# A change to a kernel

A Trainium2 kernel in raw Bass. Each change is traced through the code before it is run; then its result is given, and at the end why.

## The inputs

From the reference program:

~~~python
kernel_name = 'mk_xattn_ffn_d1_seqx_r8_02cea0'
~~~

The reference program's inputs, by name, type and shape:

~~~text
x: float32 [32, 56, 128]
ctx_1024: float32 [32, 1500, 128]
L0_xattn_Wq: float32 [128, 128]
L0_xattn_bq: float32 [128]
L0_xattn_Wk: float32 [128, 128]
L0_xattn_bk: float32 [128]
L0_xattn_Wv: float32 [128, 128]
L0_xattn_bv: float32 [128]
L0_ffn_Wq: float32 [16, 64, 128]
L0_ffn_Wk: float32 [16, 64, 128]
L0_ffn_Wv: float32 [8, 64, 128]
L0_ffn_Ws: float32 [16, 8, 128]
L0_ffn_Wd: float32 [16, 8, 128]
L0_ffn_Wo: float32 [8, 128, 64]
~~~

## The kernel

This version passes the check below. Parts that the changes do not touch are left out, as marked.

~~~python
from contextlib import ExitStack
import concourse.bass as bass
from concourse import mybir
F32 = mybir.dt.float32
F16 = mybir.dt.float16
BF16 = mybir.dt.bfloat16
ALU = mybir.AluOpType
ACT = mybir.ActivationFunctionType
AX = mybir.AxisListType
P = 128
BANK = 512
def xattn_ffn(
# ... lines 13 to 26 left out
    fwo: bass.AP,
    out: bass.AP,
):
    B, S, C = x.shape
    L = ctx.shape[1]
    H, DH, _ = fwq.shape
    E = fwv.shape[0]
    assert C == P and S == 56 and H == 16 and DH == 64 and E == 8
    NP = B // 2
    SLOT = 64
    HALF = S // 2
    TK = -(-L // P)
    RPP = L // P
    REST = L - RPP * P
    DUP = P - REST
    EPS = 1e-5
    SCALE = float(DH) ** -0.5
    HG = H // 4
# ... lines 45 to 51 stand in the diff
    with es:
        def sb(name, shape, dt=F32):
            return es.enter_context(nc.sbuf_tensor(name, shape, dt))
        def sem(name):
            return es.enter_context(nc.semaphore(name))
        ps = es.enter_context(nc.psum_tensor("ps", [P, 8, BANK], F32))
        ident = sb("ident", [P, P])
        ident16 = sb("ident16", [P, P], F16)
        diag_q = sb("diag_q", [P, S])
# ... lines 61 to 67 stand in the diff
        y_all = sb("y_all", [P, NP * C])
        bv_all = sb("bv_all", [P, C])
        bq_col = sb("bq_col", [P, 1])
        bk_col = sb("bk_col", [P, 1])
        st_ve = sb("st_ve", [P, NP])
# ... lines 73 to 80 left out
        qT = sb("qT", [P, B, SLOT])
        qk_all = sb("qk_all", [P, 2, B * S], F16)
# ... lines 83 to 86 left out
        ctxf_all = sb("ctxf_all", [P, 4 * TK * C])
        ctxf = [ctxf_all[:, TK * C * k:TK * C * (k + 1)] for k in range(4)]
        nat = [sb(f"nat{k}", [P, 2, TK * C], F16) for k in range(4)]
        ctxT = [sb(f"ctxT{b}", [P, 2 * TK * P], F16) for b in range(2)]
        qk_cur = [sb(f"qk_cur{s}", [P, 2, 2 * S], F16) for s in range(2)]
        tmax = sb("tmax", [P, 2, SLOT])
# ... lines 93 to 96 left out
        p16 = sb("p16", [P, 2, TK, 2, SLOT], F16)
        rden = sb("rden", [P, 1])
        aoT = sb("aoT", [P, 2, SLOT])
        bst = sb("bst", [P, 6])
        bst_all = sb("bst_all", [P, NP, 6])
        mv_all = sb("mv_all", [P, NP * 2])
        mv_cur = sb("mv_cur", [P, 2])
        x2_cur = sb("x2_cur", [P, C])
        fwq_nat = sb("fwq_nat", [P, H // 2, C])
        fwk_nat = sb("fwk_nat", [P, H // 2, C])
# ... lines 107 to 117 stand in the diff
        z = xn1T[:, :].rearrange("p (h n) -> p h n", h=H)
        g_sb = sb("g_sb", [P, 32, E])
        th = sb("th", [P, NQ * HG, E])
        sg = sb("sg", [P, NQ * HG, E])
        m1 = sb("m1", [P, 32])
        eq1 = sb("eq1", [P, 32, E], F16)
        r1 = sb("r1", [P, 32, E], F16)
        s1 = sb("s1", [P, 32], F16)
        oh1 = sb("oh1", [P, 32, E], F16)
        g2 = sb("g2", [P, 32, E])
        m2 = sb("m2", [P, 32])
        eq2 = sb("eq2", [P, 32, E], F16)
        r2 = sb("r2", [P, 32, E], F16)
        s2 = sb("s2", [P, 32], F16)
# ... lines 132 to 156 stand in the diff
        d_ctx = [sem(f"d_ctx{k}") for k in range(4)]
        d_out = sem("d_out")
        c_zero = sem("c_zero")
        c_id = sem("c_id")
        c_dve = sem("c_dve")
# ... lines 162 to 173 left out
        fp_act = sem("fp_act")
        fp_dve = sem("fp_dve")
        f_xh = sem("f_xh")
        f_xl = sem("f_xl")
# ... lines 178 to 205 left out
        mvd = sem("mvd")
# ... lines 207 to 212 left out
        f_xnT = sem("f_xnT")
        f_xnTe = sem("f_xnTe")
        f_g = sem("f_g")
        f_ge = sem("f_ge")
        f_th = sem("f_th")
        f_pj = sem("f_pj")
        f_pje = sem("f_pje")
# ... lines 220 to 222 left out
        f_z2e = sem("f_z2e")
        f_s = sem("f_s")
# ... lines 225 to 227 left out
        f_rs = sem("f_rs")
        f_ri = sem("f_ri")
        f_top = sem("f_top")
        f_mo = sem("f_mo")
        f_sg = sem("f_sg")
        f_mix = sem("f_mix")
# ... lines 234 to 240 stand in the diff
        f_et = sem("f_et")
        f_ete = sem("f_ete")
        f_vt = sem("f_vt")
        f_vte = sem("f_vte")
        f_vv = sem("f_vv")
        f_vve = sem("f_vve")
        f_pv = sem("f_pv")
        f_nrm = sem("f_nrm")
        f_ahi = sem("f_ahi")
        f_alo = sem("f_alo")
        f_a = sem("f_a")
        f_ae = sem("f_ae")
# ... lines 253 to 255 left out
        def after(eng, s, value):
            if not isinstance(value, int) or value > 0:
                eng.wait_ge(s, value)
# ... lines 259 to 263 left out
        def _(sp):
            sp.wait_ge(c_zero, 1)
            for b in range(2):
                sp.dma_start(x_all[SLOT * b:SLOT * b + S, :].rearrange("t (p c) -> t p c", c=C), x_v[b]).then_inc(d_x, 16)
            for dst, src in ((wq_nat[:, :], wq), (wk_nat[:, :], wk), (wv_nat[:, :], wv),
                             (bq_col[:, :], bq.rearrange("(d o) -> d o", o=1)), (bk_col[:, :], bk.rearrange("(d o) -> d o", o=1)),
                             (bv_all[:, :], bv.rearrange("(o d) -> o d", o=1).broadcast_to((P, C)))):
# ... lines 271 to 276 left out
                load(k, k)
            for dst, src in (
                (fwq_nat[:, :, :], fwq.rearrange("(k h) d c -> (h d) k c", h=2)),
                (fwk_nat[:, :, :], fwk.rearrange("(k h) d c -> (h d) k c", h=2)),
# ... lines 281 to 288 stand in the diff
                for k in range(4):
                    n = 4 * i + k
                    after(sp, nathi, n - 3)
                    after(sp, natlo, n - 3)
# ... lines 293 to 300 left out
            with sp.Fori(1, NP // 2) as i:
                loads(i)
            with sp.Fori(0, NP) as i:
                after(sp, f_y, i + 1)
                for b in range(2):
                    sp.dma_start(out.rearrange("n t c -> (n t) c")[bass.ds(i * (2 * S) + b * S, S), :],
                                 y_all[SLOT * b:SLOT * b + S, bass.ds(i * C, C)]).then_inc(d_out, 16)
            sp.wait_ge(d_out, 32 * NP)
        @block.gpsimd
        def _(pool):
            pool.memset(x_all[:, :], 0.0).then_inc(c_zero, 1)
            pool.memset(ident[:, :], 0.0).then_inc(c_id, 1)
            pool.wait_ge(c_id, 1)
            pool.affine_select(out=ident[:, :], in_=ident[:, :], compare_op=ALU.not_equal, fill=1.0, base=0,
                               pattern=[[-1, P]], channel_multiplier=1).then_inc(c_id, 1)
            pool.memset(qT[:, :, :], 0.0).then_inc(c_zero, 1)
            pool.memset(tmax[:, :, :], 0.0).then_inc(c_zero, 1)
            pool.memset(p16[:, 0, :, :, :], 1.0).then_inc(c_zero, 1)
            pool.memset(p16[:, 1, :, :, :], 0.0).then_inc(c_zero, 1)
            pool.memset(aoT[:, :, :], 0.0).then_inc(c_zero, 1)
            pool.memset(rows_of[:, :, :], 0.0).then_inc(c_zero, 1)
            pool.memset(ones16[:, :], 1.0).then_inc(c_zero, 1)
            pool.wait_ge(c_zero, 8)
            for b in range(2):
                pool.memset(rows_of[SLOT * b:SLOT * b + SLOT, b, :], -1.0).then_inc(c_zero, 1)
            pool.wait_ge(c_zero, 10)
            for e in range(E):
                pool.memset(rank[:, :, e], float(E - e)).then_inc(c_zero, 1)
            pool.memset(e_sb[:, :, :, :], 0.0).then_inc(c_zero, 1)
# ... lines 330 to 336 stand in the diff
            def low_probs(n, b, pair):
                after(pool, expd, 2 * n + 2)
                after(pool, dend, pair)
                pool.tensor_tensor(p16[:, 1, :, b, 0:S], pf[b][:, :, :], p16[:, 0, :, b, 0:S], ALU.subtract).then_inc(plo, 1)
# ... lines 341 to 362 left out
            pool.tensor_tensor(x2_all[:, :].rearrange("p (n c) -> p n c", c=C), y_all[:, :].rearrange("p (n c) -> p n c", c=C),
                               bkq[:, 0:C].unsqueeze(1).broadcast_to((P, NP, C)), ALU.mult).then_inc(xbk, 1)
            low_rows(0, 0)
            low_rows(1, 1)
            pool.wait_ge(su_dve, NG)
            queries(0, 0)
            steps(0)
            with pool.Fori(1, NP // 2 - 1) as i:
# ... lines 371 to 413 stand in the diff
            act.copy(wqT[:, :], ps[:, 0, 0:P])
            act.copy(wvT[:, :], ps[:, 0, P:2 * P]).then_inc(su_act, 1)
            for g in range(NG):
                act.wait_ge(ln_var, g + 1)
                act.sqrt(st_std[:, 4 * g:4 * g + 4], st_ve[:, 4 * g:4 * g + 4]).then_inc(ln_sqrt, 1)
            for g in range(NG):
                act.wait_ge(su_pe, 2 + g)
                act.copy(xn1T[:, GW * g:GW * (g + 1)].rearrange("p (n t) -> p n t", t=S),
                         ps[:, (5, 6, 7, 0)[g], :].rearrange("p (n t) -> p n t", t=SLOT)[:, :, 0:S]).then_inc(su_act, 1)
            act.wait_ge(c_zero, 2)
# ... lines 424 to 427 left out
            for g in range(NG):
                act.wait_ge(su_pe, 2 + 2 * NG + g)
                act.copy(qk_all[:, 0, GW * g:GW * (g + 1)], ps[:, (5, 6, 7, 0)[g], 0:GW]).then_inc(su_act, 1)
            def split_hi(n, k, turn):
                act.wait_ge(d_ctx[k], 48 * (turn + 1))
                after(act, pvd, n - 3)
                act.copy(nat[k][:, 0, :], ctxf[k][:, :]).then_inc(nathi, 1)
            def t_evac(n, b):
                after(act, tfull, 3 * n + 2)
                after(act, st_done, n - 1)
                act.copy(ctxT[b][:, 8 * P:16 * P], ps[:, (3 * b + 1) % 2, :].bitcast(F16)).then_inc(tev_a, 1)
# ... lines 439 to 461 left out
            t_evac(1, 1)
            act.wait_ge(c_zero, 5)
            steps(0)
            with act.Fori(1, NP // 2 - 1) as i:
# ... lines 466 to 479 stand in the diff
                for a in range(2):
                    last = act.copy(mT_v[:, h2, a, :, :], ps[:, 4 * h2 + a, :].rearrange("p (k c) -> p k c", c=C))
                last.then_inc(fp_act, 1)
            act.wait_ge(l2a, 1)
            act.sqrt(st_std[:, :], st_ve[:, :]).then_inc(l2b, 1)
            def xnT_evac(i):
# ... lines 486 to 494 stand in the diff
                act.copy(g_sb[:, :, :].rearrange("p (g q n) e -> p q g (n e)", g=2, q=NQ),
                         ps[:, 2, 0:2 * P].rearrange("p (q g m) -> p q g m", q=NQ, g=2)).then_inc(f_ge, 1)
                act.wait_ge(f_ge, i + 1)
                after(act, f_sg, i)
                act.activation(th[:, :, :], g_sb[:, 0:16, :], ACT.Tanh, scale=0.5).then_inc(f_th, 1)
            def iteration(i, front=True, back=True, nxt=True):
                if back:
                    after(act, f_vt, i)
                    after(act, f_vv, i - 1)
                    act.mul(vT[:, :, :, 0:S].rearrange("p h b t -> p b t h"),
                            ps[:, 6:8, 0:8 * S].rearrange("p b (t h) -> p b t h", h=8), 1.0 / (MIX_UP * PJ_UP)).then_inc(f_vte, 1)
                if front:
# ... lines 507 to 537 stand in the diff
                    after(act, f_rs, i)
                    act.activation(e_sb[:, :, :, 0:S].rearrange("p k b j -> p b k j"),
                                   ssub[:, :, :].rearrange("p (b k) j -> p b k j", b=2), ACT.Exp).then_inc(f_e, 1)
                if nxt:
# ... lines 542 to 552 stand in the diff
            iteration(1)
            with act.Fori(2, NP - 1) as i:
                iteration(i)
            iteration(NP - 1, nxt=False)
            iteration(NP, front=False, nxt=False)
        @block.vector
        def _(dve):
            v3 = lambda t: t[:, :].rearrange("p (n c) -> p n c", c=C)
            dve.wait_ge(c_id, 2)
            dve.tensor_copy(ident16[:, :], ident[:, :]).then_inc(c_dve, 1)
            for b in range(2):
                dve.tensor_copy(diag_q[SLOT * b:SLOT * b + SLOT, :], ident[SLOT * b:SLOT * b + SLOT, SLOT * b:SLOT * b + S]).then_inc(c_dve, 1)
            dve.wait_ge(d_w, 16 * NW)
            dve.tensor_copy(bk_rep[:, :], bk_col[:, 0:1].broadcast_to((P, C))).then_inc(c_bk, 1)
            dve.wait_ge(d_x, 32)
            def ln_stats(g):
# ... lines 569 to 576 left out
                dve.tensor_scalar(st_ve[:, 4 * g:4 * g + 4], mv_all[:, :].rearrange("p (n k) -> p n k", k=2)[:, 4 * g:4 * g + 4, 1],
                                  EPS, None, ALU.add).then_inc(ln_var, 1)
            def ln_apply(g):
# ... lines 580 to 582 left out
                for n in range(4 * g, 4 * g + 4):
                    last = dve.tensor_scalar(y_all[:, C * n:C * n + C], x_all[:, C * n:C * n + C], mv_all[:, 2 * n:2 * n + 1],
                                             st_rstd[:, n:n + 1], ALU.subtract, ALU.mult)
# ... lines 586 to 592 left out
                ln_apply(g)
            dve.wait_ge(ln_x, NG)
            dve.tensor_tensor(v3(x_all), v3(x_all), bv_all[:, :].unsqueeze(1).broadcast_to((P, NP, C)), ALU.add).then_inc(c_xbv, 1)
            for q in range(4):
# ... lines 597 to 603 stand in the diff
                                  qk_all[:, 0, GW * g:GW * (g + 1)], ALU.subtract).then_inc(su_dve, 1)
            def split_lo(n, k):
                after(dve, nathi, n + 1)
                dve.tensor_tensor(nat[k][:, 1, 0:7 * C], ctxf[k][:, 0:7 * C], nat[k][:, 0, 0:7 * C],
                                  ALU.subtract).then_inc(natlo, 1)
            def t_evac(n, b, c):
                after(dve, tfull, 3 * n + c + 1)
                after(dve, st_done, n - 1)
                dve.tensor_copy(ctxT[b][:, 8 * P * c:8 * P * (c + 1)], ps[:, (3 * b + c) % 2, :].bitcast(F16)).then_inc(tev_d, 1)
            def tile_max(n, pair, b):
                after(dve, st_done, n + 1)
                after(dve, tmT, pair)
                dve.tensor_reduce(tmax[:, b, 0:S], ps[:, 2 + 2 * b:4 + 2 * b, 0:6 * S].rearrange("p a (t q) -> p q a t", t=6),
                                  AX.XY, ALU.max).then_inc(tmx, 1)
            def shifts(pair):
                after(dve, tmT, pair + 1)
                dve.tensor_reduce(m_q[:, :], ps[:, 7, 0:P], AX.X, ALU.max).then_inc(mred, 1)
                dve.wait_ge(mred, pair + 1)
                dve.scalar_tensor_tensor(nshift[:, :], m_q[:, :], cq[:, bass.ds(pair, 1)], cq[:, bass.ds(pair, 1)],
                                         op0=ALU.add, op1=ALU.subtract).then_inc(nsh, 1)
                dve.wait_ge(nsh, pair + 1)
                after(dve, shd, 2 * pair)
                dve.tensor_scalar(dg[:, 0, :], diag_q[:, :], nshift[:, 0:1], None, ALU.mult).then_inc(dghi, 1)
                dve.wait_ge(dghi, pair + 1)
                dve.scalar_tensor_tensor(dg[:, 1, :], diag_q[:, :], nshift[:, 0:1], dg[:, 0, :],
                                         op0=ALU.mult, op1=ALU.subtract).then_inc(dgr, 1)
# ... lines 630 to 636 left out
            def result(pair):
# ... lines 638 to 640 left out
                dve.scalar_tensor_tensor(x2_cur[:, :], ps[:, 6, 2 * P:3 * P], rden[:, 0:1],
                                         x_all[:, bass.ds(pair * C, C)], op0=ALU.mult, op1=ALU.add).then_inc(x2d, 1)
            def moments(pair):
                dve.wait_ge(x2d, pair + 1)
                dve.bn_stats(bst[:, :], x2_cur[:, :]).then_inc(bsd, 1)
                dve.wait_ge(c_zero, 6)
# ... lines 647 to 649 left out
                dve.tensor_copy(mv_all[:, bass.ds(pair * 2, 2)], mv_cur[:, :]).then_inc(mvd, 1)
# ... lines 651 to 682 left out
            dve.tensor_reduce(cq_x[:, :], v3(x2_all), AX.X, ALU.add).then_inc(cq_r, 1)
            dve.wait_ge(cq_r, 1)
            dve.tensor_scalar(cq[:, :], cq_x[:, :], bkq[:, C:C + 1], None, ALU.add).then_inc(su_dve, 1)
            dve.wait_ge(c_zero, 6)
# ... lines 687 to 689 left out
            with dve.Fori(1, NP // 2 - 1) as i:
# ... lines 691 to 697 left out
            for h2 in range(2):
                dve.wait_ge(fp_act, 4 + h2)
                for a in range(2):
                    last = dve.tensor_tensor(mT_v[:, 1, h2, a, :, :], ps[:, 4 * h2 + a, :].rearrange("p (k c) -> p k c", c=C),
                                             mT_v[:, 0, h2, a, :, :], ALU.subtract)
                last.then_inc(fp_dve, 1)
            dve.wait_ge(mvd, NP)
            dve.tensor_scalar(st_ve[:, :], mv_all[:, :].rearrange("p (n k) -> p n k", k=2)[:, :, 1], EPS, None, ALU.add).then_inc(l2a, 1)
# ... lines 706 to 708 left out
            def normalise(i):
                after(dve, f_xnT, i)
                dve.tensor_scalar(xn[:, :], x2_all[:, bass.ds(i * C, C)], mv_all[:, bass.ds(i * 2, 1)],
                                  st_rstd[:, bass.ds(i, 1)], ALU.subtract, ALU.mult).then_inc(f_xn, 1)
            per8 = lambda t: t[:, :].unsqueeze(2).broadcast_to((P, 32, E))
            def top_two(i):
                after(dve, f_ge, i + 1)
                dve.tensor_reduce(m1[:, :], g_sb[:, :, :], AX.X, ALU.max).then_inc(t_[0], 1)
# ... lines 717 to 719 left out
                dve.tensor_tensor(r1[:, :, :], eq1[:, :, :], rank[:, :, :], ALU.mult).then_inc(t_[2], 1)
                dve.wait_ge(t_[2], i + 1)
                dve.tensor_reduce(s1[:, :], r1[:, :, :], AX.X, ALU.max).then_inc(t_[3], 1)
# ... lines 723 to 725 left out
                dve.scalar_tensor_tensor(g2[:, :, :], oh1[:, :, :], -3.0e38, g_sb[:, :, :], op0=ALU.mult, op1=ALU.add).then_inc(f_top, 1)
            def second(i):
                dve.wait_ge(f_top, i + 1)
                dve.tensor_reduce(m2[:, :], g2[:, :, :], AX.X, ALU.max).then_inc(t_[5], 1)
# ... lines 730 to 732 left out
                dve.tensor_tensor(r2[:, :, :], eq2[:, :, :], rank[:, :, :], ALU.mult).then_inc(t_[7], 1)
                dve.wait_ge(t_[7], i + 1)
                dve.tensor_reduce(s2[:, :], r2[:, :, :], AX.X, ALU.max).then_inc(t_[8], 1)
                dve.wait_ge(t_[8], i + 1)
                dve.tensor_tensor(oh2[:, :, :], r2[:, :, :], per8(s2), ALU.is_equal).then_inc(t_[9], 1)
                dve.wait_ge(t_[9], i + 1)
                after(dve, f_dm, i)
# ... lines 740 to 782 stand in the diff
                    after(dve, f_s, i + 1)
                    dve.tensor_reduce(smx[:, :], ps[:, 0:2, 0:8 * S].rearrange("p b (k j) -> p b k j", j=S), AX.X, ALU.max).then_inc(f_mx, 1)
                    dve.wait_ge(f_mx, i + 1)
                    after(dve, f_e, i)
                    dve.tensor_tensor(ssub[:, :, :].rearrange("p (b k) j -> p b k j", b=2),
                                      ps[:, 0:2, 0:8 * S].rearrange("p b (k j) -> p b k j", j=S),
# ... lines 789 to 794 stand in the diff
                    dve.tensor_tensor(y_all[:, bass.ds((i - 1) * C, C)], ps[:, 3, 0:C], x2_all[:, bass.ds((i - 1) * C, C)],
# ... lines 796 to 804 stand in the diff
            iteration(1)
            with dve.Fori(2, NP - 1) as i:
                iteration(i)
            iteration(NP - 1, nxt=False)
            iteration(NP, front=False, nxt=False)
        @block.tensor
        def _(pe):
            pe.wait_ge(c_id, 2)
            pe.wait_ge(d_w, 16 * NW)
            pe.transpose(ps[:, 0, 0:P], wq_nat[:, :], ident[:, :])
            pe.transpose(ps[:, 0, P:2 * P], wv_nat[:, :], ident[:, :]).then_inc(su_pe, 1)
# ... lines 816 to 818 left out
            for g in range(NG):
# ... lines 820 to 822 left out
                for k in range(4):
                    n = 4 * g + k
                    last = pe.transpose(ps[:, (5, 6, 7, 0)[g], P * k:P * k + P], y_all[:, C * n:C * n + C], ident[:, :])
# ... lines 826 to 833 left out
            pe.wait_ge(c_dve, 3)
            pe.wait_ge(su_dve, NG)
            pe.wait_ge(c_zero, 10)
            def turn(n, b, k, chunks=(0, 1, 2)):
                after(pe, nathi, n + 1)
                for c in chunks:
# ... lines 840 to 849 left out
                    for j in range(8 * c, 8 * c + 8):
                        last = pe.transpose(ps[:, (3 * b + c) % 2, :].bitcast(F16)[:, P * (j % 8):P * (j % 8) + P],
# ... lines 852 to 867 left out
            def max_turn(pair):
                after(pe, tmx, 2 * pair + 2)
                after(pe, mred, pair)
                pe.transpose(ps[:, 7, 0:P], tmax[:, :, :].rearrange("p b q -> p (b q)"), ident[:, :]).then_inc(tmT, 1)
            def shift(n, pair, b):
                after(pe, dgr, pair + 1)
                for a in range(2):
                    o = ps[:, 2 + 2 * b + a, 0:6 * S].rearrange("p (t q) -> p t q", t=6)
                    for part in range(2):
                        last = pe.matmul(o, rows_of[:, b, :],
                                         dg[:, part, :].unsqueeze(1).broadcast_to((P, 6, S)),
                                         start=False, stop=(part == 1), skip_group_check=True)
                last.then_inc(shd, 1)
            def values(n, pair, b, k):
# ... lines 882 to 884 left out
                o = ps[:, 6, SLOT * b:SLOT * b + S]
                for t in range(TK):
                    r = slice(0, P if t < TK - 1 else REST)
# ... lines 888 to 893 left out
            def denominator(pair):
                for part in range(2):
                    for t in range(TK):
                        r = slice(0, P if t < TK - 1 else REST)
                        last = pe.matmul(ps[:, 6, P:P + 1], p16[r, part, t, :, :].rearrange("p b q -> p (b q)"), ones16[r, :],
                                         start=(part == 0 and t == 0), stop=(part == 1 and t == TK - 1))
# ... lines 900 to 935 left out
            with pe.Fori(1, NP // 2 - 1) as i:
# ... lines 937 to 940 left out
            pe.wait_ge(tev_a, 2 * NP)
            for k in range(E // 2):
                last = pe.transpose(ps[:, 0, P * k:P * k + P], fwv_nat[:, k, :], ident[:, :])
            last.then_inc(fp_pe, 1)
# ... lines 945 to 952 stand in the diff
                    for k in range(4):
                        last = pe.matmul(ps[:, 4 * h2 + a, P * k:P * k + P], fwk_nat[DH * h2:DH * h2 + DH, 4 * a + k, :],
                                         fwq_nat[DH * h2:DH * h2 + DH, 4 * a + k, :], start=True, stop=True)
                last.then_inc(fp_pe, 1)
            values(2 * NP - 2, NP - 1, 0, 2)
            pe.wait_ge(fp_act, 2)
            head_products(0)
            values(2 * NP - 1, NP - 1, 1, 3)
            denominator(NP - 1)
            project(NP - 1)
            pe.wait_ge(expd, 4 * NP)
# ... lines 964 to 971 stand in the diff
                    o = ps[:, first_bank + k // 4, 2 * S * (k % 4):2 * S * (k % 4) + 2 * S]
                    pe.matmul(o, mT[:, 0, h, :], xn16[:, 0, :], start=True, stop=False)
                    pe.matmul(o, mT[:, 0, h, :], xn16[:, 1, :], start=False, stop=False)
                    last = pe.matmul(o, mT[:, 1, h, :], xn16[:, 0, :], start=False, stop=True)
# ... lines 976 to 982 stand in the diff
                                         wg[:, h4, :, :, :].rearrange("p g n e -> p (g n e)"), start=True, stop=True)
                last.then_inc(f_g, 1)
# ... lines 985 to 991 stand in the diff
                    for q in range(NQ):
                        for k in (2 * q, 2 * q + 1):
                            for a, b in ((0, 0), (0, 1), (1, 0)):
                                for par in range(2):
                                    o = ps[DH * par:DH * par + DH, 6 + q // 2, 224 * (q % 2):224 * (q % 2) + 224].rearrange("p (t h) -> p t h", h=8)
                                    last = pe.matmul(o, pj[:, a, k, :], dv[:, b, k, :, 8 * par:8 * par + 8],
                                                     start=(k % 2 == 0 and a + b == 0), stop=(k % 2 == 1 and a == 1))
                    last.then_inc(f_vt, 1)
                if front:
                    after(pe, f_y, i - 1)
                    for q in range(NQ):
                        for e4 in range(4):
                            last = pe.matmul(ps[32 * e4:32 * e4 + 32, 3, P * q:P * q + P].rearrange("p (a d) -> p a d", a=2),
# ... lines 1005 to 1018 stand in the diff
                    last.then_inc(f_tr, 1)
                if back:
                    after(pe, f_vte, i)
                    after(pe, f_ae, i - 1)
                    for k in range(8):
                        last = pe.transpose(ps[:, 4 + k // 4, P * (k % 4):P * (k % 4) + P],
# ... lines 1025 to 1044 stand in the diff
                    for q in range(NQ):
                        b = q // 2
                        for h4 in range(4):
                            last = pe.matmul(ps[32 * h4:32 * h4 + 32, b, 224 * (q % 2):224 * (q % 2) + 224].rearrange("p (n j) -> p n j", j=S),
                                             xnT[:, HALF * q:HALF * q + 32], z[:, h4::4, S * b:S * b + S], start=True, stop=True)
                    last.then_inc(f_s, 1)
                if nxt:
                    xn_turn(i + 1)
                if back:
                    after(pe, f_dm, i)
                    for q in range(NQ):
                        if q % 2 == 0:
# ... lines 1057 to 1064 stand in the diff
                if back:
# ... lines 1066 to 1074 stand in the diff
                    after(pe, f_sub, i + 1)
                    for k in range(K16):
                        last = pe.transpose(ps[:, k // 4, P * (k % 4):P * (k % 4) + P],
                                            e_sb[:, k, :, :].rearrange("p b j -> p (b j)"), ident[:, :])
                    last.then_inc(f_et, 1)
            pe.wait_ge(mvd, NP)
            pe.wait_ge(fp_act, 5)
# ... lines 1082 to 1084 left out
            iteration(0, back=False)
            iteration(1)
            with pe.Fori(2, NP - 1) as i:
                iteration(i)
            iteration(NP - 1, nxt=False)
            iteration(NP, front=False, nxt=False)
# ... lines 1091 to 1110 left out
~~~

## The check

Each version is built for the chip and then run in the instruction-level simulator with its race detector on. The run must end, and the outputs must be finite and agree with the reference within bounds. A version can fail by a data race, a semaphore race, a deadlock, NaN or inf, wrong values, a read of memory that it has not written, or a refusal by the build. The simulator fills memory that was never written with NaN and refuses most reads of bytes that still belong to an earlier tile. The race detector takes semaphore waits and drains, with what follows from them, as order. Queue order serves between TensorE's matmuls and transposes, except in the row-tile case below; on another engine it does not order a compute instruction's write after an earlier compute instruction's read, whatever the distance. It also counts as data races, when nothing orders them, two engines on one PSUM bank and 32-partition quadrant, reads included; two matmuls from different row tiles of one tiling mode into one bank and quadrant; and two Pool instructions in which different Q7 cores both read or both write the same 16 partitions, the cores being counted from each operand's start partition. A wait on an engine's compute instruction covers its earlier compute instructions. Most reads of SBUF or PSUM bytes last written under another tensor's name are refused, padding included.

## Change 1, to the kernel above

~~~diff
--- before.py
+++ after.py
@@ -45,7 +45,6 @@
     NQ = 4
     K16 = 2 * HG
     MIX_UP, PJ_UP = 4096.0, 16.0
-    DVE_K = 5
     x_v = x.rearrange("(p b) t c -> b t p c", b=2)
     out_v = out.rearrange("(p b) t c -> b t p c", b=2)
     es = ExitStack()
@@ -61,7 +60,7 @@
         ones16 = sb("ones16", [P, 1], F16)
         rows_of = sb("rows_of", [P, 2, P], BF16)
         diag_h = sb("diag_h", [P, HALF, H], F16)
-        diag_e = sb("diag_e", [P, HALF, E], F16)
+        diag_e = sb("diag_e", [P, HALF, E // 2], F16)
         rank = sb("rank", [P, 32, E], F16)
         x_all = sb("x_all", [P, NP * C])
         x2_all = sb("x2_all", [P, NP * C])
@@ -107,11 +106,11 @@
         fwv_nat = sb("fwv_nat", [P, E // 2, C])
         fws_nat = sb("fws_nat", [P, C])
         fwd_nat = sb("fwd_nat", [P, C])
-        fwo_nat = sb("fwo_nat", [P, E, 2, DH])
+        fwo_nat = sb("fwo_nat", [P, E // 2, 2, DH])
         mT = sb("mT", [P, 2, H, C], F16)
         wg = sb("wg", [P, 4, 2, HG, E])
         fwvT = sb("fwvT", [P, E, DH])
-        wo2 = sb("wo2", [P, E, C])
+        wo2 = sb("wo2", [P, E // 2, C])
         xn = sb("xn", [P, C])
         xnT = sb("xnT", [P, 2 * S + 4])
         xn16 = sb("xn16", [P, 2, 2 * S], F16)
@@ -132,25 +131,23 @@
         oh2 = sb("oh2", [P, 32, E], F16)
         chosen = sb("chosen", [P, 2 * NQ * HG, E], F16)
         mix = sb("mix", [P, NQ, HG, E])
-        mixf = sb("mixf", [P, NQ * 2, H])
         mixp = sb("mixp", [P, 2, NQ * 2, H], F16)
         n_dv, n_dm, n_pj = NQ * 2 * HALF * H, NQ * HG * HALF * E // 2, NQ * 2 * DH
         assert n_dv + n_dm + n_pj <= 4 * TK * C
         dv = ctxf_all[:, 0:n_dv].bitcast(F16).rearrange("p (s k t h) -> p s k t h", s=2, k=NQ * 2, h=H)
-        dm = ctxf_all[:, n_dv:n_dv + n_dm].bitcast(F16).rearrange("p (k t e) -> p k t e", k=NQ * HG, e=E)
+        dm = ctxf_all[:, n_dv:n_dv + n_dm].bitcast(F16).rearrange("p (k r t j) -> p k r t j", k=NQ * HG, r=2, j=E // 2)
         pj = ctxf_all[:, n_dv + n_dm:n_dv + n_dm + n_pj].bitcast(F16).rearrange("p (s k d) -> p s k d", s=2, d=DH)
-        pjf = sb("pjf", [P, NQ * 2, DH])
         smx = sb("smx", [P, 2 * K16])
         ssub = sb("ssub", [P, 2 * K16, S])
         e_sb = sb("e_sb", [P, K16, 2, SLOT])
         rs = sb("rs", [P, K16 * 2])
         rinv = sb("rinv", [P, K16 * 2])
-        eT = sb("eT", [P, 2, K16, P])
+        eT = sb("eT", [P, K16, P])
         vT = sb("vT", [P, H // 2, 2, SLOT])
         v_sb = sb("v_sb", [P, H, DH])
         attnf = sb("attnf", [P, 2 * K16, DH])
         ah = sb("ah", [P, 2 * K16, 2, DH], F16)
-        aT = sb("aT", [P, E, 2, SLOT])
+        aT = sb("aT", [P, E // 2, 2, SLOT])
         d_x = sem("d_x")
         d_w = sem("d_w")
         d_fw = sem("d_fw")
@@ -234,7 +231,6 @@
         f_tr = sem("f_tr")
         f_tre = sem("f_tre")
         f_d = sem("f_d")
-        f_d2 = sem("f_d2")
         f_pjl = sem("f_pjl")
         f_ml = sem("f_ml")
         f_dm = sem("f_dm")
@@ -281,8 +277,8 @@
                 (fwv_nat[:, :, :], fwv.rearrange("(k e) d c -> (e d) k c", e=2)),
                 (fws_nat[:, :], fws.rearrange("h e c -> (h e) c")),
                 (fwd_nat[:, :], fwd.rearrange("h e c -> (h e) c")),
-                (fwo_nat[:, :, 0, :], fwo.rearrange("e f d -> f e d")),
-                (fwo_nat[:, :, 1, :], fwo.rearrange("e f d -> f e d")),
+                (fwo_nat[:, :, 0, :], fwo[0:E // 2].rearrange("e f d -> f e d")),
+                (fwo_nat[:, :, 1, :], fwo[E // 2:E].rearrange("e f d -> f e d")),
             ):
                 sp.dma_start(dst, src).then_inc(d_fw, 16)
             def loads(i):
@@ -330,7 +326,6 @@
             pool.memset(vT[:, :, :, :], 0.0).then_inc(c_zero, 1)
             pool.memset(aT[:, :, :, :], 0.0).then_inc(c_zero, 1)
             pool.memset(xnT[:, :], 0.0).then_inc(c_zero, 1)
-            pool.memset(eT[:, :, :, :], 0.0).then_inc(c_zero, 1)
             def low_rows(n, k):
                 after(pool, nathi, n + 1)
                 pool.tensor_tensor(nat[k][:, 1, 7 * C:], ctxf[k][:, 7 * C:], nat[k][:, 0, 7 * C:], ALU.subtract).then_inc(natlo2, 1)
@@ -371,43 +366,6 @@
                 steps(i)
             steps(NP // 2 - 1)
             keep(NP - 1)
-            def masks(i):
-                after(pool, f_mo, i + 1)
-                after(pool, f_a, i)
-                pool.tensor_tensor(dm[:, :, :, :], chosen[:, NQ * HG:, :].unsqueeze(2).broadcast_to((P, NQ * HG, HALF, E)),
-                                   diag_e[:, :, :].unsqueeze(1).broadcast_to((P, NQ * HG, HALF, E)), ALU.mult).then_inc(f_dm, 1)
-            def low_tokens(i):
-                after(pool, f_xnTe, i + 1)
-                after(pool, f_xh, i + 1)
-                pool.tensor_tensor(xn16[:, 1, :], xnT[:, 0:2 * S], xn16[:, 0, :], ALU.subtract).then_inc(f_xl, 1)
-            def weights(i):
-                after(pool, f_tre, i + 1)
-                after(pool, f_vt, i)
-                n = 2 * NQ - DVE_K
-                for part in range(2):
-                    if part == 1:
-                        after(pool, f_ml, i + 1)
-                    last = pool.tensor_tensor(dv[:, part, DVE_K:, :, :],
-                                              mixp[:, part, DVE_K:, :].unsqueeze(2).broadcast_to((P, n, HALF, H)),
-                                              diag_h[:, :, :].unsqueeze(1).broadcast_to((P, n, HALF, H)), ALU.mult)
-                last.then_inc(f_d2, 1)
-            def low_experts(i):
-                after(pool, f_pje, i + 1)
-                after(pool, f_vt, i)
-                pool.tensor_tensor(pj[:, 1, :, :], pjf[:, :, :], pj[:, 0, :, :], ALU.subtract).then_inc(f_pjl, 1)
-            pool.wait_ge(c_dve, 11)
-            pool.wait_ge(mvd, NP)
-            def after_choice(i, nxt=True):
-                low_experts(i)
-                weights(i)
-                if nxt:
-                    low_tokens(i + 1)
-                masks(i)
-            low_tokens(0)
-            after_choice(0)
-            with pool.Fori(1, NP - 1) as i:
-                after_choice(i)
-            after_choice(NP - 1, nxt=False)
         @block.scalar
         def _(act):
             act.wait_ge(su_pe, 1)
@@ -466,14 +424,14 @@
                 steps(i)
             steps(NP // 2 - 1)
             act.wait_ge(fp_pe, 1)
-            act.copy(fwvT[:, :, :], ps[:, 0, :].rearrange("p (e d) -> p e d", e=E)).then_inc(fp_act, 1)
+            act.mul(fwvT[:, :, :], ps[:, 0, :].rearrange("p (e d) -> p e d", e=E), PJ_UP).then_inc(fp_act, 1)
             act.wait_ge(fp_pe, 2)
             for g in range(2):
                 last = act.copy(wg[:, :, g, :, :].rearrange("p a b e -> p b a e"),
                                 ps[:, 1, P * g:P * g + P].rearrange("p (b a e) -> p b a e", b=HG, a=4))
             last.then_inc(fp_act, 1)
             act.wait_ge(fp_pe, 3)
-            act.copy(wo2[:, :, :], ps[:, 2:4, :].rearrange("p a (e f) -> p (a e) f", f=C)).then_inc(fp_act, 1)
+            act.copy(wo2[:, :, :], ps[:, 2, :].rearrange("p (j f) -> p j f", f=C)).then_inc(fp_act, 1)
             mT_v = mT[:, 0, :, :].rearrange("p (a k h) c -> p h a k c", a=2, h=2)
             for h2 in range(2):
                 act.wait_ge(fp_pe, 4 + h2)
@@ -486,9 +444,9 @@
                 after(act, f_xnT, i + 1)
                 after(act, f_s, i)
                 act.copy(xnT[:, 0:2 * S].rearrange("p (b t) -> p b t", b=2),
-                         ps[:, 2, 0:P].rearrange("p (b t) -> p b t", b=2)[:, :, 0:S]).then_inc(f_xnTe, 1)
+                         ps[:, 5, 0:P].rearrange("p (b t) -> p b t", b=2)[:, :, 0:S]).then_inc(f_xnTe, 1)
                 act.copy(xn16[:, 0, :].rearrange("p (b t) -> p b t", b=2),
-                         ps[:, 2, 0:P].rearrange("p (b t) -> p b t", b=2)[:, :, 0:S]).then_inc(f_xh, 1)
+                         ps[:, 5, 0:P].rearrange("p (b t) -> p b t", b=2)[:, :, 0:S]).then_inc(f_xh, 1)
             def gates_out(i):
                 after(act, f_g, i + 1)
                 after(act, f_top, i)
@@ -507,31 +465,34 @@
                     after(act, f_pj, i + 1)
                     after(act, f_vt, i)
                     after(act, f_pjl, i)
-                    act.mul(pjf[:, :, :], ps[:, 3, :].rearrange("p (q d) -> p q d", d=DH), PJ_UP)
-                    act.mul(pj[:, 0, :, :], ps[:, 3, :].rearrange("p (q d) -> p q d", d=DH), PJ_UP).then_inc(f_pje, 1)
+                    act.copy(pj[:, 0, :, :], ps[:, 3, :].rearrange("p (q d) -> p q d", d=DH)).then_inc(f_pje, 1)
                     after(act, f_z1, i + 1)
                     after(act, f_s, i)
                     act.mul(z[:, 0:8, :].rearrange("p (a k) n -> p a (k n)", a=2), ps[:, 0:2, 0:8 * S], SCALE).then_inc(f_z1e, 1)
                     after(act, f_tr, i + 1)
                     after(act, f_d, i)
-                    after(act, f_d2, i)
-                    act.mul(mixp[:, 0, :, :], ps[:, 3, 0:P].rearrange("p (q h) -> p q h", h=H), MIX_UP)
-                    act.mul(mixf[:, :, :], ps[:, 3, 0:P].rearrange("p (q h) -> p q h", h=H), MIX_UP).then_inc(f_tre, 1)
+                    act.copy(mixp[:, 0, :, :], ps[:, 2, 0:P].rearrange("p (q h) -> p q h", h=H)).then_inc(f_tre, 1)
                 if back:
                     after(act, f_vv, i)
-                    after(act, f_pv, 2 * i - 2)
+                    after(act, f_pv, i - 1)
                     act.copy(v_sb[:, :, :].rearrange("p (a h) d -> p a (h d)", a=2), ps[:, 4:6, :]).then_inc(f_vve, 1)
                 if front:
                     after(act, f_z2, i + 1)
                     after(act, f_s, i)
                     act.mul(z[:, 8:16, :].rearrange("p (a k) n -> p a (k n)", a=2), ps[:, 2:4, 0:8 * S], SCALE).then_inc(f_z2e, 1)
+                if back:
+                    after(act, f_a, i - 1)
+                    for b in range(2):
+                        k = slice(K16 * b, K16 * b + K16)
+                        after(act, f_nrm, 2 * i - 1 + b)
+                        act.copy(ah[:, k, 0, :], attnf[:, k, :]).then_inc(f_ahi, 1)
                 if nxt:
                     xnT_evac(i + 1)
                 if back:
                     after(act, f_a, i)
                     after(act, f_o, i - 1)
-                    act.copy(aT[:, :, :, 0:S].rearrange("p e b t -> p b t e"),
-                             ps[:, 4:6, 0:8 * S].rearrange("p b (t e) -> p b t e", e=E)).then_inc(f_ae, 1)
+                    act.copy(aT[:, :, :, 0:S],
+                             ps[:, 4, 0:8 * S].rearrange("p (b t j) -> p j b t", b=2, j=E // 2)).then_inc(f_ae, 1)
                 if front:
                     after(act, f_sub, i + 1)
                     after(act, f_et, i)
@@ -542,11 +503,9 @@
                     gates_out(i + 1)
                 if front:
                     after(act, f_et, i + 1)
-                    after(act, f_pv, 2 * i)
-                    for b in range(2):
-                        r = slice(SLOT * b, SLOT * b + SLOT)
-                        act.copy(eT[r, b, :, :].rearrange("p (a k) n -> p a (k n)", a=2), ps[r, 0:2, :]).then_inc(f_ete, 1)
-            act.wait_ge(c_zero, 23)
+                    after(act, f_pv, i)
+                    act.copy(eT[:, :, :].rearrange("p (a k) n -> p a (k n)", a=2), ps[:, 0:2, :]).then_inc(f_ete, 1)
+            act.wait_ge(c_zero, 22)
             xnT_evac(0)
             gates_out(0)
             iteration(0, back=False)
@@ -597,7 +556,7 @@
                 r = slice(32 * q, 32 * q + 32)
                 cut = ident[r, 32 * q:32 * q + HALF].unsqueeze(2)
                 dve.tensor_copy(diag_h[r, :, :], cut.broadcast_to((32, HALF, H))).then_inc(c_dve, 1)
-                dve.tensor_copy(diag_e[r, :, :], cut.broadcast_to((32, HALF, E))).then_inc(c_dve, 1)
+                dve.tensor_copy(diag_e[r, :, :], cut.broadcast_to((32, HALF, E // 2))).then_inc(c_dve, 1)
             for g in range(NG):
                 dve.wait_ge(su_act, 2 + 2 * NG + g)
                 dve.tensor_tensor(qk_all[:, 1, GW * g:GW * (g + 1)], ps[:, (5, 6, 7, 0)[g], 0:GW],
@@ -740,43 +699,62 @@
                 dve.tensor_tensor(chosen[:, :, :], oh1[:, :, :], oh2[:, :, :], ALU.add).then_inc(f_mo, 1)
             def mixing(i):
                 after(dve, f_th, i + 1)
-                dve.tensor_scalar(sg[:, :, :], th[:, :, :], 0.5, 0.5, ALU.mult, ALU.add).then_inc(f_sg, 1)
+                dve.tensor_scalar(sg[:, :, :], th[:, :, :], 0.5 * MIX_UP, 0.5 * MIX_UP, ALU.mult, ALU.add).then_inc(f_sg, 1)
                 dve.wait_ge(f_sg, i + 1)
                 dve.wait_ge(f_mo, i + 1)
                 after(dve, f_tr, i)
                 dve.tensor_tensor(mix[:, :, :, :].rearrange("p q n e -> p (q n) e"), sg[:, :, :], chosen[:, 0:NQ * HG, :],
                                   ALU.mult).then_inc(f_mix, 1)
+            def low_tokens(i):
+                after(dve, f_xh, i + 1)
+                after(dve, f_s, i)
+                dve.tensor_tensor(xn16[:, 1, :].rearrange("p (b t) -> p b t", b=2),
+                                  ps[:, 5, 0:P].rearrange("p (b t) -> p b t", b=2)[:, :, 0:S],
+                                  xn16[:, 0, :].rearrange("p (b t) -> p b t", b=2), ALU.subtract).then_inc(f_xl, 1)
+            def masks(i):
+                dve.wait_ge(f_mo, i + 1)
+                after(dve, f_a, i)
+                dve.tensor_tensor(dm[:, :, :, :, :].rearrange("p k r t j -> p (k r) t j"),
+                                  chosen[:, NQ * HG:, :].rearrange("p k (r j) -> p (k r) j", r=2).unsqueeze(2).broadcast_to((P, 2 * NQ * HG, HALF, E // 2)),
+                                  diag_e[:, :, :].unsqueeze(1).broadcast_to((P, 2 * NQ * HG, HALF, E // 2)), ALU.mult).then_inc(f_dm, 1)
             def iteration(i, front=True, back=True, nxt=True):
                 if front:
                     mixing(i)
+                    after(dve, f_pje, i + 1)
+                    after(dve, f_vt, i)
+                    dve.tensor_tensor(pj[:, 1, :, :], ps[:, 3, :].rearrange("p (q d) -> p q d", d=DH), pj[:, 0, :, :],
+                                      ALU.subtract).then_inc(f_pjl, 1)
                 if nxt:
                     normalise(i + 1)
                 if back:
                     after(dve, f_e, i)
-                    dve.tensor_reduce(rs[:, :], e_sb[:, :, :, :].rearrange("p k b j -> p (k b) j"), AX.X, ALU.add).then_inc(f_rs, 1)
+                    dve.tensor_reduce(rs[:, :], e_sb[:, :, :, 0:S].rearrange("p k b j -> p (k b) j"), AX.X, ALU.add).then_inc(f_rs, 1)
                     dve.wait_ge(f_rs, i)
                     dve.reciprocal(rinv[:, :], rs[:, :]).then_inc(f_ri, 1)
                 if front:
                     after(dve, f_tre, i + 1)
                     after(dve, f_vt, i)
-                    dve.tensor_tensor(mixp[:, 1, :, :], mixf[:, :, :], mixp[:, 0, :, :], ALU.subtract).then_inc(f_ml, 1)
-                    dve.wait_ge(f_ml, i + 1)
+                    dve.tensor_tensor(mixp[:, 1, :, :], ps[:, 2, 0:P].rearrange("p (q h) -> p q h", h=H), mixp[:, 0, :, :],
+                                      ALU.subtract).then_inc(f_ml, 1)
                     for part in range(2):
-                        last = dve.tensor_tensor(dv[:, part, 0:DVE_K, :, :],
-                                                 mixp[:, part, 0:DVE_K, :].unsqueeze(2).broadcast_to((P, DVE_K, HALF, H)),
-                                                 diag_h[:, :, :].unsqueeze(1).broadcast_to((P, DVE_K, HALF, H)), ALU.mult)
+                        if part == 1:
+                            dve.wait_ge(f_ml, i + 1)
+                        last = dve.tensor_tensor(dv[:, part, :, :, :],
+                                                 mixp[:, part, :, :].unsqueeze(2).broadcast_to((P, 2 * NQ, HALF, H)),
+                                                 diag_h[:, :, :].unsqueeze(1).broadcast_to((P, 2 * NQ, HALF, H)), ALU.mult)
                     last.then_inc(f_d, 1)
                 if back:
                     after(dve, f_ri, i)
+                    after(dve, f_pv, i)
+                    for b in range(2):
+                        k = slice(K16 * b, K16 * b + K16)
+                        dve.tensor_tensor(attnf[:, k, :], ps[:, 6 + b, :].rearrange("p (k d) -> p k d", d=DH),
+                                          rinv[:, :].rearrange("p (k b) -> p b k", b=2)[:, b, :].unsqueeze(2).broadcast_to((P, K16, DH)),
+                                          ALU.mult).then_inc(f_nrm, 1)
                     after(dve, f_a, i - 1)
                     for b in range(2):
                         k = slice(K16 * b, K16 * b + K16)
-                        after(dve, f_pv, 2 * i - 1 + b)
-                        dve.tensor_tensor(attnf[:, k, :], ps[:, 6 + b, :].rearrange("p (k d) -> p k d", d=DH),
-                                          rinv[:, :].rearrange("p (k b) -> p b k", b=2)[:, b, :].unsqueeze(2).broadcast_to((P, K16, DH)),
-                                          ALU.mult).then_inc(f_nrm, 1)
                         dve.wait_ge(f_nrm, 2 * i - 1 + b)
-                        dve.tensor_copy(ah[:, k, 0, :], attnf[:, k, :]).then_inc(f_ahi, 1)
                         dve.wait_ge(f_ahi, 2 * i - 1 + b)
                         dve.tensor_tensor(ah[:, k, 1, :], attnf[:, k, :], ah[:, k, 0, :], ALU.subtract).then_inc(f_alo, 1)
                 if front:
@@ -789,6 +767,10 @@
                                       smx[:, :].rearrange("p (b k) -> p b k", b=2).unsqueeze(3).broadcast_to((P, 2, K16, S)),
                                       ALU.subtract).then_inc(f_sub, 1)
                 if nxt:
+                    low_tokens(i + 1)
+                if front:
+                    masks(i)
+                if nxt:
                     top_two(i + 1)
                 if back:
                     after(dve, f_o, i)
@@ -796,9 +778,10 @@
                                       ALU.add).then_inc(f_y, 1)
                 if nxt:
                     second(i + 1)
-            dve.wait_ge(c_zero, 23)
+            dve.wait_ge(c_zero, 22)
             dve.wait_ge(x2c, NP)
             normalise(0)
+            low_tokens(0)
             top_two(0)
             second(0)
             iteration(0, back=False)
@@ -945,8 +928,8 @@
             pe.transpose(ps[:, 1, 0:P], fws_nat[:, :], ident[:, :])
             pe.transpose(ps[:, 1, P:2 * P], fwd_nat[:, :], ident[:, :]).then_inc(fp_pe, 1)
             pe.wait_ge(expd, 4 * NP - 2)
-            for e in range(E):
-                last = pe.transpose(ps[:, 2 + e // 4, P * (e % 4):P * (e % 4) + P], fwo_nat[:, e, :, :].rearrange("p a d -> p (a d)"), ident[:, :])
+            for j in range(E // 2):
+                last = pe.transpose(ps[:, 2, P * j:P * j + P], fwo_nat[:, j, :, :].rearrange("p r d -> p (r d)"), ident[:, :])
             last.then_inc(fp_pe, 1)
             def head_products(h2):
                 for a in range(2):
@@ -964,8 +947,8 @@
             head_products(1)
             def xn_turn(i):
                 after(pe, f_xn, i + 1)
-                after(pe, f_z2e, i)
-                pe.transpose(ps[:, 2, 0:P], xn[:, :], ident[:, :]).then_inc(f_xnT, 1)
+                after(pe, f_vve, i)
+                pe.transpose(ps[:, 5, 0:P], xn[:, :], ident[:, :]).then_inc(f_xnT, 1)
             def z_heads(h0, first_bank):
                 for h in range(h0, h0 + 8):
                     k = h - h0
@@ -976,7 +959,7 @@
                 return last
             def gates(i):
                 after(pe, f_xnTe, i + 1)
-                after(pe, f_xh, i + 1)
+                after(pe, f_z2e, i)
                 for q in range(NQ):
                     for h4 in range(4):
                         last = pe.matmul(ps[32 * h4:32 * h4 + 32, 2, 64 * q:64 * q + 64], xnT[:, HALF * q:HALF * q + 32],
@@ -985,7 +968,6 @@
             def iteration(i, front=True, back=True, nxt=True):
                 if back:
                     after(pe, f_d, i)
-                    after(pe, f_d2, i)
                     after(pe, f_pjl, i)
                     after(pe, f_pje, i)
                     after(pe, f_nrm, 2 * i - 2)
@@ -1005,14 +987,14 @@
                                              xnT[:, HALF * q:HALF * q + 32],
                                              fwvT[:, e4::4, :], start=True, stop=True)
                     last.then_inc(f_pj, 1)
-                    after(pe, f_ete, 2 * i)
+                    after(pe, f_ete, i)
                     after(pe, f_xl, i + 1)
                     z_heads(0, 0).then_inc(f_z1, 1)
                     after(pe, f_mix, i + 1)
-                    after(pe, f_pje, i + 1)
+                    after(pe, f_ge, i + 1)
                     for h4 in range(4):
                         for e4 in range(4):
-                            o = ps[32 * e4:32 * e4 + 32, 3, 0:P].rearrange("p (q a h) -> p q a h", q=NQ, a=2)
+                            o = ps[32 * e4:32 * e4 + 32, 2, 0:P].rearrange("p (q a h) -> p q a h", q=NQ, a=2)
                             first = 8 * (h4 % 2) + h4 // 2
                             last = pe.matmul(o[:, :, :, first:first + 7:2], ident[:, 32 * h4:32 * h4 + 32],
                                              mix[:, :, :, e4::4].rearrange("p q n a -> p q a n"), start=True, stop=True)
@@ -1025,20 +1007,24 @@
                                             vT[:, k, :, :].rearrange("p b t -> p (b t)"), ident[:, :])
                     last.then_inc(f_vv, 1)
                 if front:
-                    after(pe, f_ge, i + 1)
+                    after(pe, f_pje, i + 1)
+                    after(pe, f_pjl, i + 1)
                     after(pe, f_tre, i + 1)
+                    after(pe, f_ml, i + 1)
                     z_heads(8, 2).then_inc(f_z2, 1)
                 if back:
-                    after(pe, f_ete, 2 * i)
+                    after(pe, f_ete, i)
                     after(pe, f_vve, i)
-                    for b in range(2):
-                        for half in range(2):
-                            for hg in range(HG):
-                                for h4 in range(4):
+                    pe.wait_ge(c_id, 2)
+                    for half in range(2):
+                        for hg in range(HG):
+                            for h4 in range(4):
+                                for b in range(2):
+                                    r = slice(SLOT * b, SLOT * b + SLOT)
                                     last = pe.matmul(ps[32 * h4:32 * h4 + 32, 6 + b, 256 * half + 64 * hg:256 * half + 64 * hg + 64],
-                                                     eT[:, b, HG * half + hg, 32 * h4:32 * h4 + 32],
-                                                     v_sb[:, 4 * hg + h4, :], start=True, stop=True)
-                        last.then_inc(f_pv, 1)
+                                                     eT[r, HG * half + hg, 32 * h4:32 * h4 + 32],
+                                                     v_sb[r, 4 * hg + h4, :], start=True, stop=True)
+                    last.then_inc(f_pv, 1)
                 if front:
                     after(pe, f_z1e, i + 1)
                     after(pe, f_z2e, i + 1)
@@ -1057,8 +1043,11 @@
                             after(pe, f_alo, 2 * i - 1 + q // 2)
                         for hg in range(HG):
                             n = HG * q + hg
-                            last = pe.matmul(ps[:, 4 + q // 2, 224 * (q % 2):224 * (q % 2) + 224], ah[:, n, :, :].rearrange("p a d -> p (a d)"),
-                                             dm[:, n, :, :].rearrange("p t e -> p (t e)"), start=(hg == 0), stop=(hg == HG - 1))
+                            for a in range(2):
+                                for r in range(2):
+                                    last = pe.matmul(ps[DH * r:DH * r + DH, 4, 2 * S * q:2 * S * q + 2 * S], ah[:, n, a, :],
+                                                     dm[:, n, r, :, :].rearrange("p t j -> p (t j)"),
+                                                     start=(hg + a == 0), stop=(hg == HG - 1 and a == 1))
                     last.then_inc(f_a, 1)
                 if nxt:
                     gates(i + 1)
@@ -1066,9 +1055,9 @@
                     after(pe, f_ae, i)
                     if front:
                         after(pe, f_z2e, i + 1)
-                    for e in range(E):
-                        last = pe.matmul(ps[:, 3, 0:C], aT[:, e, :, :].rearrange("p b t -> p (b t)"), wo2[:, e, :],
-                                         start=(e == 0), stop=(e == E - 1))
+                    for j in range(E // 2):
+                        last = pe.matmul(ps[:, 3, 0:C], aT[:, j, :, :].rearrange("p b t -> p (b t)"), wo2[:, j, :],
+                                         start=(j == 0), stop=(j == E // 2 - 1))
                     last.then_inc(f_o, 1)
                 if front:
                     after(pe, f_e, i + 1)
~~~

### Trace

1. Hunks in order.
- DVE_K goes. diag_e, fwo_nat, wo2 and aT halve to E//2 = 4. mixf and pjf go. dm becomes (k, r, t, j). eT becomes [P, K16, P].
- f_d2 goes. fwo loads as two halves. The eT memset goes, and c_zero waits drop from 23 to 22.
- Pool loses masks, low_tokens, weights and low_experts. DVE takes them.
- ACT: fwvT is scaled by PJ_UP; wo2 reads only bank 2; xn is evacuated from bank 5; pj, mixp, ahi, aT and eT evacuations change; f_pv and f_ete count one per trip.
- DVE: MIX_UP enters sg; the low parts of pj, mixp and xn16 are read straight from banks 3, 2 and 5; rs sums 0:S.
- PE: xn transpose goes to bank 5, mix transpose to bank 2, PV uses 64-row tiles, A goes to bank 4 in two partition halves, and o uses four terms.

2. c_zero count. The first set gives 8, the two rows_of writes make 10, eight rank writes 18, then e_sb 19, vT 20, aT 21, xnT 22. The waits of 22 match. Is eT now read unwritten? The copy covers `ps[:, 0:2, :]`, all 128 rows and 1024 columns, after eight transposes of 128. It is fully written.

3. Padding. eT rows 56:64 of each half come from e_sb padding, memset to 0. v_sb rows 56:64 come from vT padding, also 0. aT columns 56:64 keep their memset. PV over r = 0:64 or 64:128 contracts the same products that the zeroed halves gave before. rs over 0:S only drops zeros.

4. Expert layout. chosen "(r j)" gives e = 4r+j. fwo_nat[f, j, r, d] holds fwo[4r+j], and its transpose puts (r d) on partitions, in 4 × 128 = 512 columns of bank 2. A writes `ps[DH*r:..., 4, 112q:112q+112]` in (t j) order; 28·4 = 112, four q make 448 = 8·S, and "(b t j)" with t = 56 has q = 2b + half. aT[r d, j, b, t] times wo2[r d, j, f] is therefore the right sum. The hi and lo parts now accumulate over a instead of across partitions.

5. Do A's starts clobber one another? For q = 0 each r starts at hg+a == 0; r = 0 covers quadrants 0 and 1, r = 1 covers 2 and 3. The Trainium skill's PSUM page states that `first_mm` clears bits over the bank and only the written quadrants, so the interleaved r groups are separate. The q groups run one after another, and clearing bits leaves data.

6. Scaling. fwvT ×16 replaces pjf ×16, and sg gets 0.5·4096 twice for the later ×4096. Both are powers of two. vT still divides by MIX_UP·PJ_UP. The values written to fp16 are those of before.

7. PV row tiles. Row tile 0 writes only bank 6, row tile 64 only bank 7 (`6 + b`), with columns 32*h4. No bank is shared. Is the single f_pv on the last (b = 1) matmul enough for bank 6? The Trainium skill's tensor engine page says matmuls complete in program order, so it covers them. The earlier vt writes to banks 6 and 7 are followed by f_vte, which PE waits for before vv. Operands start at matching partitions 0 or 64. The added c_id wait is already met.

8. Counts for f_pv and f_ete. In trip i PV raises f_pv to i. ACT's v_sb write waits i-1; the eT write waits i; DVE's attnf waits i. Trip 1: v_sb waits 0, eT waits 1 after PV of pair 0. f_ete is i+1 after trip i, and z1 in trip i waits i. At trip NP, PV waits f_ete NP, raised in NP-1.

9. Bank 5. xn_turn(i+1) waits `f_vve, i`, so v is evacuated. ACT reads it for xnTe and xh, then DVE's low_tokens waits f_xh, so ACT and DVE do not overlap. The next vv writes bank 5 after z1 waited `f_xl, i + 1`. In trip NP no new xn was written, and f_xl NP was waited in NP-1. xn_turn(0) waits f_xn, which follows DVE's fp_dve reads, and fp_act 5 covers ACT's.

10. Bank 2. The mix transpose waits f_ge i+1; ACT copies it, DVE subtracts after f_tre, and z2 waits f_tre and f_ml. gates(i+1) waits f_z2e i+1. Bank 3: pj is copied by ACT, then read by DVE after f_pje; z2 waits f_pje and f_pjl; o waits f_z2e. In trip NP there is no f_y wait before o. The A waits on f_alo 2NP-1 and 2NP come from DVE instructions issued after y of NP-1, so they cover that read.

11. SBUF reuse.
- mixp0 is rewritten after f_d i; mixp1 after f_tre, which followed f_d i.
- xn16 low waits f_s; xn16 hi is rewritten after f_s, and z_heads had waited f_xl.
- attnf in trip i overwrites what DVE's own alo read in i-1. Queue order does not serve, but f_pv i follows A of i-1, which waited f_alo. Closed.
- ah hi on ACT waits f_a i-1. dm waits f_a i. chosen is rewritten after f_dm i+1, which also covers mixing's read. rinv is rewritten after f_e i, and ACT waited f_nrm before that exp.

12. Removed Pool waits: mvd NP and c_dve 11. Are diag_e and the ctxf overlay safe for DVE? diag_e precedes su_dve on DVE; PE waits su_dve NG, and DVE later waits f_xh, which follows from PE work. dm lies in ctxf_all: 3584+1792+512 = 5888. TK follows from 24 transposes per turn, so TK = 12 and 4·12·128 = 6144. DVE's first dm write comes after f_xh and f_s, hence after PE consumed the last nat splits. The printed Pool natlo2 wait on PE is left out; moments of the last pair need it in any sound version.

13. Deadlock, middle trip. DVE: mix, pj low, xn, rs, dv, attnf, alo, sub, low_tokens, masks, top_two. PE: vt, pj, z1, mixT, vv, z2, PV, s, xn turn, A, gates, o, et. PV needs v_sb, and f_ete i from the trip before, so attnf can run; ACT's z2e precedes ahi and needs z2, which needs pjl and ml, both before attnf. s and xn turn precede xnT_evac; A needs alo and f_dm i from the trip before. No cycle. Trips 0, NP-1 and NP only drop members.

14. Operands. Each new DVE op reads one PSUM tensor and one SBUF tensor and writes fp16 to SBUF; masks is P,32,28,4. All legal. SBUF use shrinks.

15. No fault is found. The riskiest new access is bank 5, shared by the v transposes and xn; `after(pe, f_vve, i)` and the f_xl wait before z1 close it. The forecast is a pass, with leftover doubt over the left-out PE start-up lines and the 64-row by 32-column tiles.

Verdict before the run: it passes the check (chance of passing: 85 in 100).

### Result

The version deadlocked.

~~~text
DeadlockException: Deadlock detected!
simulate(): machine quiescent with 7 timeline(s) still parked — deadlock:
  Core 0: ACT waits for PE, PE waits for ACT.
  The program has branches, so an instruction said to be still to come may never run.
  Core 0: ACT is stuck at I-664 (EventSemaphore, just before kernel.py:446): f_xnT (Sem162) is 1 and must be >= 2. PE I-3457 (Matmult, kernel.py:951) would add 1, but PE is stuck at it; 2 more instructions would add to it.
  Core 0: PE is stuck at I-3457 (Matmult, kernel.py:951): f_vve (Sem194) is 0 and must be >= 1. ACT I-690 (TensorCopy, kernel.py:478) would add 1, but comes 16 instructions after I-664, where ACT is stuck; 3 more instructions would add to it.
  Core 0: PL is stuck at I-4716 (EventSemaphore, just after kernel.py:338): barrier_Pool_Activation_PE_DVE_SP_gather (Sem96) is 0 and must be >= 4. SP I-4713 (Drain) would add 1, but comes 7 instructions after I-4732, where SP is stuck; 3 more instructions would add to it.
  Core 0: SP is stuck at I-4732 (FusedRegOps, just before kernel.py:302): f_y (Sem202) is 0 and must be >= 1. DVE I-1441 (TensorTensor, kernel.py:777) would add 1, but comes 48 instructions after I-1357, where DVE is stuck; 3 more instructions would add to it.
  Core 0: DVE is stuck at I-1357 (EventSemaphore, just before kernel.py:711): f_xh (Sem125) is 1 and must be >= 2. ACT I-666 (TensorCopy, kernel.py:448) would add 1, but comes 2 instructions after I-664, where ACT is stuck; 2 more instructions would add to it.
~~~

## Trying a fix

PE stands at the transpose of `xn_turn` with `f_vve` 0 and 1 needed; ACT waits for `f_xnT` 2, DVE for `f_xh` 2. `iteration(0, back=False)` calls `xn_turn(1)`, whose changed line `after(pe, f_vve, i)` therefore asks for 1. ACT adds to `f_vve` only under `if back:`, so trip 0 adds nothing and trip i ends at i. The old `f_z2e` did reach i + 1 in trip i, so its index was right; swapping in `f_vve` made it one too high. Step 9 read the argument as the trip number. The repair must ask, in `xn_turn(i)`, for the v copy of trip i - 1: `f_vve` at i - 1. Adding an increment in trip 0 would break the other counts. `gates` keeps a correct `f_z2e, i`; `low_tokens` needs only `f_s, i`.

~~~diff
--- before.py
+++ after.py
@@ -948,5 +948,5 @@
             def xn_turn(i):
                 after(pe, f_xn, i + 1)
-                after(pe, f_vve, i)
+                after(pe, f_vve, i - 1)
                 pe.transpose(ps[:, 5, 0:P], xn[:, :], ident[:, :]).then_inc(f_xnT, 1)
             def z_heads(h0, first_bank):
~~~

Trip 0 now skips the wait, and trip i asks for i, which ACT's copy to `v_sb` supplies before `xn_turn(i + 1)` writes bank 5. The earlier xn readers are covered by the `f_xl` wait before z1, in trip 0 too. No count or space changes. Trips 1 to NP have not run yet, so a race in PV's 64-row tiles, in bank 4 or on DVE could still show; the recount of their waits finds none. Chance of passing: 85 in 100.

The patched version passed the check.

The run confirms that the wrong count was the only fault the check finds; the patched version was not run on a chip. The patch cures it and keeps the whole change. It adds no order, since PE in trip i already waits for `f_vve` at i before PV. The cause's "`low_tokens` needs only `f_s, i`" is false: it also has `after(dve, f_xh, i + 1)`.

## Why change 1 failed

A wait cannot be met by an increment that is queued behind a wait for work which the waiter does only after its own wait; the rule comes from the code and the message. Before the change `after(pe, f_z2e, i)` guarded xn's bank with a count of the front stage. The Trainium skill's page on debugging hangs lists unsatisfiable semaphore waits as a cause of hangs, so a chip would hang too (not run).

The trace in hindsight. Step 9 went wrong: "xn_turn(i+1) waits `f_vve, i`, so v is evacuated". Putting i+1 into `after(pe, f_vve, i)` gives `f_vve` >= i+1.

Step 13 then listed the order of work without a count for `f_vve`, concluded "No cycle", and closed with "Trips 0, NP-1 and NP only drop members". What trip 0 drops is precisely the `if back:` copy that increments `f_vve`. The middle trip it examined is also unsatisfiable, needing i+1 when only i has been reached. Step 15 picked out bank 5 as the riskiest access but repeated the error, naming `after(pe, f_vve, i)` as one of the waits that close it. Step 14 is false in a point that does no harm: `masks` reads `chosen` and `diag_e`, and the `dv` products read `mixp` and `diag_h`, all in SBUF, so not every new DVE instruction reads a PSUM tensor. In the patched version the argument is `i - 1`, and the bank is guarded as step 9 intended.

Step 8 had counted `f_pv` and `f_ete` with real values; the same count for `f_vve` at `xn_turn(1)` would have shown the cycle.

To carry over. When a wait is moved to another semaphore, substitute the actual argument at each call and compare it with the highest count that the semaphore can reach while the waiter stands there, beginning with a trip that skips some of its increments.
